# A change to a kernel

A Trainium2 kernel in raw Bass. Each change is traced through the code before it is run; then its result is given, and at the end why.

## The reference

~~~python
import numpy as np
import jax
import jax.numpy as jnp
def _softmax(x, axis=-1):
    return jax.nn.softmax(x, axis=axis)
def _gelu(x):
    return jax.nn.gelu(x, approximate=True)
def _silu(x):
    return jax.nn.silu(x)
def _sigmoid(x):
    return jax.nn.sigmoid(x)
def _layernorm(x, axis=-1, eps=1e-05):
    m = jnp.mean(x, axis=axis, keepdims=True)
    v = jnp.var(x, axis=axis, keepdims=True)
    return (x - m) / jnp.sqrt(v + eps)
def _scatter_add(tgt, idx, src, axis=0):
    return tgt.at[idx].add(src)
def _segment_sum(src, seg, n):
    return jax.ops.segment_sum(src, seg, n)
kernel_name = 'mk_adj_resnorm_d2_adj_r2_4facb4'
def setup_inputs(seed: int=0):
    np.random.seed(seed)
    _w = jnp.asarray
    def _rec_inputs():
        import jax
        import jax.numpy as jnp
        _gk = jax.random.key(seed)
        x = -0.0005207 + 1.001 * jax.random.normal(jax.random.fold_in(_gk, 1), (4096, 128), jnp.float32)
        _w = (1.0 + jnp.arange(4096, dtype=jnp.float32)) ** (-0.5)
        _w = _w / _w.mean()
        _pij = jnp.clip(0.000976562 * _w[:, None] * _w[None, :], 0.0, 1.0)
        _a = jax.random.uniform(jax.random.fold_in(_gk, 2), (4096, 4096)) < _pij
        adj = _a.astype(jnp.int32)
        return (x, adj)
    x, adj = _rec_inputs()
    def _L0_gnn_setup():
        import jax, jax.numpy as jnp
        import numpy as np
        N, D = (8192, 128)
        key = jax.random.key(seed)
        k1, k2 = jax.random.split(key)
        x = jax.random.normal(k1, (N, D), dtype=jnp.float32)
        adj = jax.random.randint(k2, (N, N), 0, 2, dtype=jnp.int32)
        return {'x': x, 'adj': adj}
    _L0_gnn_all = _L0_gnn_setup()
    _L0_gnn_in = {k: v for k, v in _L0_gnn_all.items() if k in ()}
    del _L0_gnn_all
    def _L1_gnn_setup():
        import jax, jax.numpy as jnp
        import numpy as np
        N = 4096
        D_IN = 128
        D_HID = 128
        D_OUT = 128
        key = jax.random.key(seed)
        k_x, k_a, k0, k1, k2, k3 = jax.random.split(key, 6)
        x = jax.random.normal(k_x, (N, D_IN), dtype=jnp.float32)
        adj_matrix = jax.random.randint(k_a, (N, N), 0, 2, dtype=jnp.int32)
        s0 = 1.0 / np.sqrt(D_IN)
        s1 = 1.0 / np.sqrt(D_HID)
        w_self_0 = jax.random.uniform(k0, (D_HID, D_IN), jnp.float32, -s0, s0)
        w_neigh_0 = jax.random.uniform(k1, (D_HID, D_IN), jnp.float32, -s0, s0)
        w_self_1 = jax.random.uniform(k2, (D_OUT, D_HID), jnp.float32, -s1, s1)
        w_neigh_1 = jax.random.uniform(k3, (D_OUT, D_HID), jnp.float32, -s1, s1)
        return {'x': x, 'adj_matrix': adj_matrix, 'w_self_0': w_self_0, 'w_neigh_0': w_neigh_0, 'w_self_1': w_self_1, 'w_neigh_1': w_neigh_1}
    _L1_gnn_all = _L1_gnn_setup()
    _L1_gnn_in = {k: v for k, v in _L1_gnn_all.items() if k in ('w_self_0', 'w_neigh_0', 'w_self_1', 'w_neigh_1')}
    del _L1_gnn_all
    return {'x': x, 'adj': adj, 'L1_gnn_w_self_0': _L1_gnn_in['w_self_0'], 'L1_gnn_w_neigh_0': _L1_gnn_in['w_neigh_0'], 'L1_gnn_w_self_1': _L1_gnn_in['w_self_1'], 'L1_gnn_w_neigh_1': _L1_gnn_in['w_neigh_1']}
def reference(x, adj, L1_gnn_w_self_0, L1_gnn_w_neigh_0, L1_gnn_w_self_1, L1_gnn_w_neigh_1):
    import jax
    import jax.numpy as jnp
    def _L0_gnn_ref(x, adj):
        import jax, jax.numpy as jnp
        import numpy as np
        N, D = (8192, 128)
        a = adj.astype(x.dtype)
        return x + jnp.matmul(a, x)
    def _L1_gnn_ref(x, adj_matrix, w_self_0, w_neigh_0, w_self_1, w_neigh_1):
        import jax, jax.numpy as jnp
        import numpy as np
        N = 4096
        D_IN = 128
        D_HID = 128
        D_OUT = 128
        A = adj_matrix.astype(x.dtype)
        def layer(h, w_self, w_neigh):
            neigh = A @ h
            return jax.nn.relu(h @ w_self.T + neigh @ w_neigh.T)
        h = layer(x, w_self_0, w_neigh_0)
        return layer(h, w_self_1, w_neigh_1)
    x = _layernorm(x + _L0_gnn_ref(x, adj), axis=-1)
    x = _layernorm(x + _L1_gnn_ref(x, adj, L1_gnn_w_self_0, L1_gnn_w_neigh_0, L1_gnn_w_self_1, L1_gnn_w_neigh_1), axis=-1)
    return x
_drawn_inputs = setup_inputs
def setup_inputs(seed=0):
    import zlib
    import numpy as np
    out = dict(_drawn_inputs(seed))
    spreads = {}
    factors = {}
    for name, (base, spread) in spreads.items():
        noise = np.random.default_rng([zlib.crc32(name.encode()), seed]).standard_normal(out[name].shape)
        drawn = base * np.exp(spread * noise) if base else spread * noise
        out[name] = jnp.asarray(drawn.astype(out[name].dtype))
    for name, factor in factors.items():
        out[name] = (out[name] * factor).astype(out[name].dtype)
    return out
~~~

## The kernel

This version passes the check below.

~~~python
from contextlib import ExitStack
import concourse.bass as bass
from concourse import mybir
F32 = mybir.dt.float32
F16 = mybir.dt.float16
BF16 = mybir.dt.bfloat16
F8 = mybir.dt.float8e4
I32 = mybir.dt.int32
U32 = mybir.dt.uint32
ALU = mybir.AluOpType
ACT = mybir.ActivationFunctionType
AX = mybir.AxisListType
P = 128
N = 4096
D = 128
TILES = N // P
GT = 4
GW = GT * P
GROUPS = N // GW
CHUNKS = TILES // GT
CW = GT * GW
NCHUNK = GROUPS * CHUNKS
SLOTS = 3
HELD = 4
EPS = 1e-5
SPLIT_EXP = 14
EXP_MASK = 0x7F800000
EXP_ONE = 1 << 23
def held_schedule():
    order = [(g, j) for last in range(GROUPS) for g in range(HELD) for j in range(GROUPS)
             if max(g, j) == last]
    order.sort(key=lambda b: (max(b), 0 if b[1] < max(b) else 1, b[0], b[1]))
    at, n = {}, 0
    for s in range(1, GROUPS):
        for c in range(1, CHUNKS, 2):
            if n < len(order):
                g, j = order[n]
                if g < s and (j < s - 1 or (j == s - 1 and c >= 5)):
                    at[(s, c)] = order[n]
                    n += 1
    return at, sorted(order[n:])
def graph_layers(nc, x, adj_t, wn0, wn0_t, ws0_t, w1_t, x1_dram, out):
    held_at, held_rest = held_schedule()
    held_first, held_last = {}, {}
    for b in [held_at[k] for k in sorted(held_at)] + held_rest:
        held_first.setdefault(b[0], b)
        held_last[b[0]] = b
    with ExitStack() as ctx:
        def sb(name, shape, dt):
            return ctx.enter_context(nc.sbuf_tensor(name, shape, dt))
        def sem(name):
            return ctx.enter_context(nc.semaphore(name))
        a8 = sb("a8", [P, GROUPS, TILES, GW], F8)
        stage = sb("stage", [P, SLOTS, CW], I32)
        xparts = sb("xparts", [P, TILES, 2 * D], F16)
        gparts = sb("gparts", [P, TILES, 2 * D], F16)
        rows = sb("rows", [P, TILES, D], F32)
        turned = sb("turned", [P, GW], F32)
        junk = sb("junk", [P, CW // 2], BF16)
        wn0t_sb = sb("wn0t_sb", [P, D], F32)
        ws0t_sb = sb("ws0t_sb", [P, D], F32)
        w1t_sb = sb("w1t_sb", [P, 2 * D], F32)
        ident = sb("ident", [P, P], F32)
        ones = sb("ones", [P, P], F32)
        peaks = sb("peaks", [P, 16], F32)
        bound = sb("bound", [P, 4], F32)
        brow = sb("brow", [P, 4], F32)
        clamped = sb("clamped", [P, 4], F32)
        expo = sb("expo", [P, 4], I32)
        scale = sb("scale", [P, 4], F32)
        inv = sb("inv", [P, 4], F32)
        two_sx = sb("two_sx", [P, 1], F32)
        eps_sx = sb("eps_sx", [P, 1], F32)
        eps_t = sb("eps_t", [P, 1], F32)
        stats = sb("stats", [P, GT, 6], F32)
        mv = sb("mv", [P, GT, 2], F32)
        std = sb("std", [P, GT], F32)
        rstd = sb("rstd", [P, GT], F32)
        widest = sb("widest", [P, NCHUNK], F32)
        ps = ctx.enter_context(nc.psum_tensor("ps", [P, 8, GW], F32))
        sums1 = ps[:, 0:2, :].rearrange("p b (t c) -> p (b t) c", t=2)
        MA, MB = 2, 3
        def acc_bank(g):
            return 4 + g if g < HELD else (0, 1, 4, 5)[g - HELD]
        P3_BANKS = (0, 1, 6, 7)
        g1 = xparts[:].bitcast(F32)
        x_in = [sem(f"x_in{q}") for q in range(4)]
        w_in = sem("w_in")
        adj_in = [sem(f"adj_in{k}") for k in range(SLOTS)]
        consts_ready = sem("consts_ready")
        bound_ready = sem("bound_ready")
        act_chain = sem("act_chain")
        dve_chain = sem("dve_chain")
        peaks_ready = sem("peaks_ready")
        peaks_turned = sem("peaks_turned")
        row_ready = sem("row_ready")
        spread = sem("spread")
        scale_ready = sem("scale_ready")
        x_hi = sem("x_hi")
        x_lo = sem("x_lo")
        cast_done = sem("cast_done")
        checked = sem("checked")
        pass1_done = sem("pass1_done")
        pass1_read = sem("pass1_read")
        var_ready = sem("var_ready")
        std_ready = sem("std_ready")
        x1_ready = sem("x1_ready")
        x1_turned = sem("x1_turned")
        x1t_ready = sem("x1t_ready")
        x1_stored = sem("x1_stored")
        g0_done = sem("g0_done")
        rt_done = sem("rt_done")
        rt_copied = sem("rt_copied")
        g0_hi = sem("g0_hi")
        g0_lo = sem("g0_lo")
        pass2_done = sem("pass2_done")
        h1_summed = sem("h1_summed")
        h1_ready = sem("h1_ready")
        g1u_done = sem("g1u_done")
        g1_copied = sem("g1_copied")
        u_copied = sem("u_copied")
        g1_peak = sem("g1_peak")
        g1_hi = sem("g1_hi")
        g1_lo = sem("g1_lo")
        x1_back = [sem(f"x1_back{h}") for h in range(2)]
        pass3_done = sem("pass3_done")
        pass3_read = sem("pass3_read")
        var3_ready = sem("var3_ready")
        std3_ready = sem("std3_ready")
        out_ready = sem("out_ready")
        out_stored = sem("out_stored")
        by_node = lambda t: t.rearrange("(n p) d -> p n d", p=P)
        x_nodes, x1_nodes, out_nodes = by_node(x), by_node(x1_dram), by_node(out)
        block = ctx.enter_context(nc.Block())
        @block.sync
        def _(sp):
            q = TILES // 4
            for k in range(4):
                sp.dma_start(rows[:, k * q:(k + 1) * q, :], x_nodes[:, k * q:(k + 1) * q, :]).then_inc(x_in[k], 16)
            sp.dma_start(turned[:, 0:D], wn0).then_inc(w_in, 16)
            sp.dma_start(wn0t_sb[:], wn0_t).then_inc(w_in, 16)
            sp.dma_start(ws0t_sb[:], ws0_t).then_inc(w_in, 16)
            sp.dma_start(w1t_sb[:], w1_t).then_inc(w_in, 16)
            for n in range(SLOTS):
                sp.dma_start(stage[:, n, :], adj_t[n]).then_inc(adj_in[n], 16)
            rounds = (NCHUNK - SLOTS) // SLOTS
            with sp.Fori(0, rounds) as r:
                for k in range(SLOTS):
                    sp.wait_ge(cast_done, r * SLOTS + (k + 1))
                    sp.wait_ge(checked, r * SLOTS + (k + 1))
                    sp.dma_start(stage[:, k, :], adj_t[bass.ds(r * SLOTS + (SLOTS + k), 1)].rearrange("o p c -> p (o c)")
                                 ).then_inc(adj_in[k], 16)
            for n in range(SLOTS + rounds * SLOTS, NCHUNK):
                sp.wait_ge(cast_done, n - SLOTS + 1)
                sp.wait_ge(checked, n - SLOTS + 1)
                sp.dma_start(stage[:, n % SLOTS, :], adj_t[n]).then_inc(adj_in[n % SLOTS], 16)
            half = TILES // 2
            for h in range(2):
                sp.wait_ge(g1_hi, GROUPS // 2 * (h + 1))
                sp.wait_ge(g1_lo, GROUPS // 2 * (h + 1))
                sp.wait_ge(x1_stored, 16 * GROUPS)
                sp.dma_start(g1[:, h * half:(h + 1) * half, :], x1_nodes[:, h * half:(h + 1) * half, :]
                             ).then_inc(x1_back[h], 16)
            stores = 0
            for t in range(TILES):
                if t % GT == GT - 1 and t < TILES - GT:
                    sp.wait_ge(out_ready, t + 1)
                    sp.dma_start(out_nodes[:, t + 1 - GT:t + 1, :], rows[:, t + 1 - GT:t + 1, :]).then_inc(out_stored, 16)
                    stores += 1
                elif t >= TILES - GT:
                    sp.wait_ge(out_ready, t + 1)
                    sp.dma_start(out_nodes[:, t:t + 1, :], rows[:, t:t + 1, :]).then_inc(out_stored, 16)
                    stores += 1
            sp.wait_ge(out_stored, 16 * stores)
        @block.gpsimd
        def _(pool):
            nc.gpsimd.memset(ident[:], 0.0).then_inc(consts_ready, 1)
            nc.gpsimd.memset(ones[:], 1.0).then_inc(consts_ready, 1)
            nc.gpsimd.memset(eps_t[:], EPS).then_inc(consts_ready, 1)
            pool.wait_ge(consts_ready, 3)
            nc.gpsimd.affine_select(out=ident[:], in_=ident[:], compare_op=ALU.not_equal, fill=1.0, base=0,
                                    pattern=[[-1, P]], channel_multiplier=1).then_inc(consts_ready, 1)
        @block.scalar
        def _(act):
            act.wait_ge(w_in, 16 * 4)
            nc.scalar.activation(turned[:, D:2 * D], turned[:, 0:D], ACT.Square, accum_out=peaks[:, 15:16]).then_inc(act_chain, 1)
            act.wait_ge(act_chain, 1)
            nc.scalar.activation(bound[:, 1:2], peaks[:, 15:16], ACT.Sqrt, scale=float(D)).then_inc(bound_ready, 1)
            def cast(n):
                act.wait_ge(adj_in[n % SLOTS], 16 * (n // SLOTS + 1))
                g, c = divmod(n, CHUNKS)
                nc.scalar.activation(a8[:, g, c * GT:(c + 1) * GT, :],
                                     stage[:, n % SLOTS, :].rearrange("p (t i) -> p t i", t=GT),
                                     ACT.Copy, saturate=False).then_inc(cast_done, 1)
            def group_std(s):
                act.wait_ge(var_ready, s + 1)
                nc.scalar.activation(std[:], mv[:, :, 1], ACT.Sqrt, bias=eps_sx[:]).then_inc(std_ready, 1)
            def copy_x1t(s):
                act.wait_ge(x1_turned, s + 1)
                nc.scalar.activation(turned[:], ps[:, MA, :], ACT.Copy).then_inc(x1t_ready, 1)
                act.wait_ge(x1_ready, s + 1)
                act.dma_start(x1_nodes[:, s * GT:(s + 1) * GT, :], rows[:, s * GT:(s + 1) * GT, :]).then_inc(x1_stored, 16)
            def split_g0(s):
                act.wait_ge(g0_done, s + 1)
                nc.scalar.activation(gparts[:, s * GT:(s + 1) * GT, 0:D], ps[:, MB, :].rearrange("p (t d) -> p t d", t=GT),
                                     ACT.Copy, scale=scale[:, 1:2]).then_inc(g0_hi, 1)
            def copy_rt(s):
                act.wait_ge(rt_done, s + 1)
                act.wait_ge(x1_stored, 16 * (s + 1))
                nc.scalar.activation(rows[:, s * GT:(s + 1) * GT, :].rearrange("p t d -> p (t d)"), ps[:, MA, :],
                                     ACT.Copy).then_inc(rt_copied, 1)
            def split_x(c):
                nc.scalar.activation(xparts[:, c * GT:(c + 1) * GT, 0:D], rows[:, c * GT:(c + 1) * GT, :],
                                     ACT.Copy, scale=scale[:, 0:1]).then_inc(x_hi, 1)
            for s in range(GROUPS):
                for c in range(CHUNKS):
                    cast(s * CHUNKS + c)
                    if s == 0:
                        if c == 0:
                            act.wait_ge(scale_ready, 1)
                        split_x(c)
                    elif c == 0:
                        group_std(s - 1)
                    elif c == 1:
                        copy_x1t(s - 1)
                    elif c == 3:
                        split_g0(s - 1)
                        copy_rt(s - 1)
            group_std(GROUPS - 1)
            copy_x1t(GROUPS - 1)
            split_g0(GROUPS - 1)
            copy_rt(GROUPS - 1)
            for g in range(GROUPS):
                act.wait_ge(h1_summed, g + 1)
                if g == 0:
                    act.wait_ge(rt_done, GROUPS)
                else:
                    act.wait_ge(g1u_done, g)
                nc.scalar.activation(turned[:], rows[:, g * GT:(g + 1) * GT, :].rearrange("p t d -> p (t d)"),
                                     ACT.Relu).then_inc(h1_ready, 1)
                act.wait_ge(g1u_done, g + 1)
                nc.scalar.activation(g1[:, g * GT:(g + 1) * GT, :], ps[:, MA, :].rearrange("p (t d) -> p t d", t=GT),
                                     ACT.Copy).then_inc(g1_copied, 1)
                act.wait_ge(h1_ready, g + 1)
                nc.scalar.activation(rows[:, g * GT:(g + 1) * GT, :], ps[:, MB, :].rearrange("p (t d) -> p t d", t=GT),
                                     ACT.Copy).then_inc(u_copied, 1)
            act.wait_ge(scale_ready, 2)
            act.wait_ge(pass2_done, GROUPS)
            act.wait_ge(g1_copied, GROUPS)
            for g in range(GROUPS):
                nc.scalar.activation(gparts[:, g * GT:(g + 1) * GT, 0:D], g1[:, g * GT:(g + 1) * GT, :],
                                     ACT.Copy, scale=scale[:, 2:3]).then_inc(g1_hi, 1)
            for t in range(TILES):
                act.wait_ge(var3_ready, t + 1)
                nc.scalar.activation(std[:, 0:1], mv[:, 0, 1:2], ACT.Sqrt, bias=eps_t[:]).then_inc(std3_ready, 1)
        @block.tensor
        def _(pe):
            def turn_peaks(cols, banks_free):
                for sem_, value in banks_free:
                    pe.wait_ge(sem_, value)
                for k, col in enumerate(cols):
                    mm = pe.matmul(ps[0:1, MA, k * P:(k + 1) * P], bound[:, col:col + 1], ident[:], start=True, stop=True)
                mm.then_inc(peaks_turned, 1)
            def spread_peaks(count, n):
                pe.wait_ge(row_ready, n)
                pe.matmul(ps[:, MB, 0:count], ones[0:1, :], brow[0:1, 0:count], start=True, stop=True).then_inc(spread, 1)
            def pass1_chunk(s, c):
                pe.wait_ge(cast_done, s * CHUNKS + c + 1)
                if s == 0:
                    pe.wait_ge(x_lo, c + 1)
                elif c == 0:
                    pe.wait_ge(pass1_read, s)
                for j in range(c * GT, (c + 1) * GT):
                    for t in range(GT):
                        mm = pe.matmul(sums1[:, t, :], a8[:, s, j, t * P:(t + 1) * P], xparts[:, j, :],
                                       start=(j == 0 and t % 2 == 0), stop=(j == TILES - 1), skip_group_check=True)
                if c == CHUNKS - 1:
                    mm.then_inc(pass1_done, 1)
            def turn_x1(s):
                pe.wait_ge(x1_ready, s + 1)
                if s >= 1:
                    pe.wait_ge(rt_copied, s)
                for t in range(GT):
                    mm = pe.transpose(ps[:, MA, t * P:(t + 1) * P], rows[:, s * GT + t, :], ident[:])
                mm.then_inc(x1_turned, 1)
            def small_products0(s):
                pe.wait_ge(x1t_ready, s + 1)
                if s >= 1:
                    pe.wait_ge(g0_lo, s)
                for t in range(GT):
                    mm = pe.matmul(ps[:, MB, t * P:(t + 1) * P], turned[:, t * P:(t + 1) * P], wn0t_sb[:],
                                   start=True, stop=True)
                mm.then_inc(g0_done, 1)
                pe.matmul(ps[:, MA, :], ws0t_sb[:], turned[:], start=True, stop=True).then_inc(rt_done, 1)
            def pass2_block(g, jg):
                pe.wait_ge(g0_lo, jg + 1)
                first = held_first[g] == (g, jg) if g < HELD else jg == 0
                last = held_last[g] == (g, jg) if g < HELD else jg == GROUPS - 1
                for j in range(jg * GT, (jg + 1) * GT):
                    for part in range(2):
                        mm = pe.matmul(ps[:, acc_bank(g), :], gparts[:, j, part * D:(part + 1) * D], a8[:, g, j, :],
                                       start=(first and j == jg * GT and part == 0),
                                       stop=(last and j == jg * GT + GT - 1 and part == 1))
                if last:
                    mm.then_inc(pass2_done, 1)
            def small_products1(g):
                pe.wait_ge(h1_ready, g + 1)
                if g == 0:
                    pe.wait_ge(rt_copied, GROUPS)
                else:
                    pe.wait_ge(u_copied, g)
                for part, bank in enumerate((MA, MB)):
                    for t in range(GT):
                        mm = pe.matmul(ps[:, bank, t * P:(t + 1) * P], turned[:, t * P:(t + 1) * P],
                                       w1t_sb[:, part * D:(part + 1) * D], start=True, stop=True)
                mm.then_inc(g1u_done, 1)
            pe.wait_ge(consts_ready, 4)
            pe.wait_ge(w_in, 16 * 4)
            turn_peaks((0, 1), [(peaks_ready, 1), (bound_ready, 1)])
            spread_peaks(2, 1)
            for s in range(GROUPS):
                for c in range(CHUNKS):
                    pass1_chunk(s, c)
                    if s and c == 0:
                        turn_x1(s - 1)
                    if s and c == 2:
                        small_products0(s - 1)
                    if (s, c) in held_at:
                        pass2_block(*held_at[(s, c)])
            first_rest = [b for b in held_rest if b[1] < GROUPS - 1]
            last_rest = [b for b in held_rest if b[1] == GROUPS - 1]
            half = len(first_rest) // 2
            for b in first_rest[:half]:
                pass2_block(*b)
            turn_x1(GROUPS - 1)
            for b in first_rest[half:]:
                pass2_block(*b)
            small_products0(GROUPS - 1)
            for g, jg in last_rest:
                pass2_block(g, jg)
                if g >= 1:
                    small_products1(g - 1)
            for g in range(HELD, GROUPS):
                if g >= HELD + 2:
                    pe.wait_ge(h1_summed, g - HELD - 2 + 1)
                else:
                    pe.wait_ge(pass1_read, GROUPS)
                for jg in range(GROUPS):
                    pass2_block(g, jg)
                small_products1(g - 1)
            small_products1(GROUPS - 1)
            turn_peaks((2,), [(peaks_ready, 2), (g1_copied, GROUPS)])
            pe.wait_ge(u_copied, GROUPS)
            spread_peaks(1, 2)
            for t in range(TILES):
                bank = P3_BANKS[t % 4]
                if t >= 4:
                    pe.wait_ge(pass3_read, t - 3)
                else:
                    pe.wait_ge(h1_summed, GROUPS)
                for j in range(TILES):
                    if t == 0 and j % GT == 0:
                        pe.wait_ge(g1_lo, j // GT + 1)
                    mm = pe.matmul(ps[:, bank, 0:2 * D], a8[:, t // GT, j, (t % GT) * P:(t % GT + 1) * P], gparts[:, j, :],
                                   start=(j == 0), stop=(j == TILES - 1))
                mm.then_inc(pass3_done, 1)
        @block.vector
        def _(dve):
            steps = [0]
            def link(ins):
                steps[0] += 1
                ins.then_inc(dve_chain, 1)
                dve.wait_ge(dve_chain, steps[0])
            def make_scales(first, count, n):
                dve.wait_ge(peaks_turned, n)
                nc.vector.tensor_reduce(brow[0:1, 0:count], ps[0:1, MA, 0:count * P].rearrange("p (k i) -> p k i", k=count),
                                        AX.X, ALU.max).then_inc(row_ready, 1)
                dve.wait_ge(spread, n)
                cols = slice(first, first + count)
                link(nc.vector.tensor_scalar(clamped[:, cols], ps[:, MB, 0:count], 2.0 ** -36, 2.0 ** 100, ALU.max, ALU.min))
                link(nc.vector.tensor_scalar(expo[:, cols], clamped[:, cols].bitcast(I32), EXP_MASK, None, ALU.bitwise_and))
                link(nc.vector.tensor_scalar(inv[:, cols].bitcast(I32), expo[:, cols], float(SPLIT_EXP * EXP_ONE), None,
                                             ALU.subtract))
                link(nc.vector.tensor_scalar(scale[:, cols].bitcast(I32), expo[:, cols], -1.0,
                                             float((2 * 127 + SPLIT_EXP) * EXP_ONE), ALU.mult, ALU.add))
            def check_range(n):
                dve.wait_ge(adj_in[n % SLOTS], 16 * (n // SLOTS + 1))
                if n:
                    dve.wait_ge(checked, n)
                v = stage[:, n % SLOTS, :].bitcast(U32)
                nc.vector.tensor_tensor_reduce(junk[:], v[:, 0:CW // 2], v[:, CW // 2:CW], 1.0, 0.0, ALU.add, ALU.max,
                                               widest[:, n:n + 1]).then_inc(checked, 1)
            def norm_stats(s):
                r = rows[:, s * GT:(s + 1) * GT, :]
                dve.wait_ge(pass1_done, s + 1)
                link(nc.vector.scalar_tensor_tensor(r, r, two_sx[:], sums1[:, :, 0:D], ALU.mult, ALU.add))
                nc.vector.tensor_tensor(r, r, sums1[:, :, D:2 * D], ALU.add).then_inc(pass1_read, 1)
                dve.wait_ge(pass1_read, s + 1)
                for t in range(GT):
                    ins = nc.vector.bn_stats(stats[:, t, :], rows[:, s * GT + t, :])
                link(ins)
                for t in range(GT):
                    ins = nc.vector.bn_aggr(mv[:, t, :], stats[:, t, :])
                ins.then_inc(var_ready, 1)
            def normalize(s):
                dve.wait_ge(std_ready, s + 1)
                link(nc.vector.reciprocal(rstd[:], std[:]))
                for t in range(GT):
                    r = rows[:, s * GT + t, :]
                    ins = nc.vector.tensor_scalar(r, r, mv[:, t, 0:1], rstd[:, t:t + 1], ALU.subtract, ALU.mult)
                ins.then_inc(x1_ready, 1)
            def split_g0_lo(s):
                dve.wait_ge(g0_hi, s + 1)
                tiles = slice(s * GT, (s + 1) * GT)
                nc.vector.scalar_tensor_tensor(gparts[:, tiles, D:2 * D], ps[:, MB, :].rearrange("p (t d) -> p t d", t=GT),
                                               scale[:, 1:2], gparts[:, tiles, 0:D], ALU.mult, ALU.subtract
                                               ).then_inc(g0_lo, 1)
            for q in range(4):
                dve.wait_ge(x_in[q], 16)
                ins = nc.vector.tensor_reduce(peaks[:, q:q + 1], rows[:, 8 * q:8 * (q + 1), :], AX.XY, ALU.max,
                                              apply_absolute_value=True)
            link(ins)
            nc.vector.tensor_reduce(bound[:, 0:1], peaks[:, 0:4], AX.X, ALU.max).then_inc(peaks_ready, 1)
            make_scales(0, 2, 1)
            nc.vector.tensor_scalar(two_sx[:], scale[:, 0:1], 2.0, None, ALU.mult)
            nc.vector.tensor_scalar(eps_sx[:], scale[:, 0:1], scale[:, 0:1], EPS, ALU.mult, ALU.mult
                                    ).then_inc(scale_ready, 1)
            for s in range(GROUPS):
                for c in range(CHUNKS):
                    if s == 0:
                        dve.wait_ge(x_hi, c + 1)
                        tiles = slice(c * GT, (c + 1) * GT)
                        nc.vector.scalar_tensor_tensor(xparts[:, tiles, D:2 * D], rows[:, tiles, :], scale[:, 0:1],
                                                       xparts[:, tiles, 0:D], ALU.mult, ALU.subtract).then_inc(x_lo, 1)
                    elif c == 0:
                        norm_stats(s - 1)
                    elif c == 1:
                        normalize(s - 1)
                    elif c == 4:
                        split_g0_lo(s - 1)
                    check_range(s * CHUNKS + c)
            norm_stats(GROUPS - 1)
            normalize(GROUPS - 1)
            split_g0_lo(GROUPS - 1)
            for g in range(GROUPS):
                dve.wait_ge(pass2_done, g + 1)
                dve.wait_ge(rt_copied, g + 1)
                r = rows[:, g * GT:(g + 1) * GT, :].rearrange("p t d -> p (t d)")
                nc.vector.scalar_tensor_tensor(r, ps[:, acc_bank(g), :], inv[:, 1:2], r, ALU.mult, ALU.add
                                               ).then_inc(h1_summed, 1)
                dve.wait_ge(g1_copied, g + 1)
                nc.vector.tensor_reduce(peaks[:, g:g + 1], g1[:, g * GT:(g + 1) * GT, :], AX.XY, ALU.max,
                                        apply_absolute_value=True).then_inc(g1_peak, 1)
            dve.wait_ge(g1_peak, GROUPS)
            nc.vector.tensor_reduce(bound[:, 2:3], peaks[:, 0:GROUPS], AX.X, ALU.max).then_inc(peaks_ready, 1)
            make_scales(2, 1, 2)
            nc.vector.memset(peaks[:, 15:16], 0.0).then_inc(scale_ready, 1)
            for g in range(GROUPS):
                dve.wait_ge(g1_hi, g + 1)
                tiles = slice(g * GT, (g + 1) * GT)
                nc.vector.scalar_tensor_tensor(gparts[:, tiles, D:2 * D], g1[:, tiles, :], scale[:, 2:3],
                                               gparts[:, tiles, 0:D], ALU.mult, ALU.subtract).then_inc(g1_lo, 1)
            for t in range(TILES):
                r = rows[:, t, :]
                bank = P3_BANKS[t % 4]
                dve.wait_ge(pass3_done, t + 1)
                dve.wait_ge(u_copied, t // GT + 1)
                link(nc.vector.scalar_tensor_tensor(r, ps[:, bank, 0:D], inv[:, 2:3], r, ALU.mult, ALU.add))
                nc.vector.scalar_tensor_tensor(r, ps[:, bank, D:2 * D], inv[:, 2:3], r, ALU.mult, ALU.add
                                               ).then_inc(pass3_read, 1)
                dve.wait_ge(pass3_read, t + 1)
                dve.wait_ge(x1_back[t // (TILES // 2)], 16)
                link(nc.vector.scalar_tensor_tensor(r, r, 0.0, g1[:, t, :], ALU.max, ALU.add))
                link(nc.vector.bn_stats(stats[:, 0, :], r))
                nc.vector.bn_aggr(mv[:, 0, :], stats[:, 0, :]).then_inc(var3_ready, 1)
                dve.wait_ge(std3_ready, t + 1)
                link(nc.vector.reciprocal(rstd[:, 0:1], std[:, 0:1]))
                nc.vector.tensor_scalar(r, r, mv[:, 0, 0:1], rstd[:, 0:1], ALU.subtract, ALU.mult).then_inc(out_ready, 1)
def kernel(x, adj, L1_gnn_w_self_0, L1_gnn_w_neigh_0, L1_gnn_w_self_1, L1_gnn_w_neigh_1):
    import numpy as np
    import concourse.bacc as bacc
    from concourse.bass_utils import run_bass_kernel_spmd
    adj_t = np.ascontiguousarray(
        np.asarray(adj).reshape(GROUPS, GW, CHUNKS, GT, P).transpose(0, 2, 4, 3, 1)).reshape(NCHUNK, P, CW)
    wn1_t, ws1_t = np.asarray(L1_gnn_w_neigh_1).T, np.asarray(L1_gnn_w_self_1).T
    arrays = {
        "in_x": np.ascontiguousarray(x),
        "in_adj_t": adj_t,
        "in_wn0": np.ascontiguousarray(L1_gnn_w_neigh_0),
        "in_wn0_t": np.ascontiguousarray(np.asarray(L1_gnn_w_neigh_0).T),
        "in_ws0_t": np.ascontiguousarray(np.asarray(L1_gnn_w_self_0).T),
        "in_w1_t": np.ascontiguousarray(np.concatenate([wn1_t, ws1_t], axis=1)),
    }
    nc = bacc.Bacc("TRN2", target_bir_lowering=False, num_devices=1)
    aps = [nc.dram_tensor(k, a.shape, mybir.dt.from_np(a.dtype), kind="ExternalInput").ap() for k, a in arrays.items()]
    x1_dram = nc.dram_tensor("x1_dram", (N, D), F32, kind="Internal").ap()
    out = nc.dram_tensor("out_0", (N, D), F32, kind="ExternalOutput").ap()
    graph_layers(nc, *aps, x1_dram, out)
    r = run_bass_kernel_spmd(nc, [arrays], core_ids=[0])
    return r.results[0]["out_0"]
~~~

## The check

Each version is built for the chip and then run in the instruction-level simulator with its race detector on. The run must end, and the outputs must be finite and agree with the reference within bounds. A version can fail by a data race, a semaphore race, a deadlock, NaN or inf, wrong values, a read of memory that it has not written, or a refusal by the build. The simulator fills memory that was never written with NaN and refuses most reads of bytes that still belong to an earlier tile.

## Change 1, to the kernel above

~~~diff
--- before.py
+++ after.py
@@ -21,8 +21,10 @@
 CW = GT * GW
 NCHUNK = GROUPS * CHUNKS
 SLOTS = 3
-HELD = 4
+HELD = 5
+ACT_TILES = 3
 EPS = 1e-5
+C_STATS, C_STD, C_NORM, C_TURN, C_COPY, C_SMALL, C_SPLIT, C_SELF, C_COPY_RT = 0, 1, 1, 1, 2, 3, 4, 5, 6
 SPLIT_EXP = 14
 EXP_MASK = 0x7F800000
 EXP_ONE = 1 << 23
@@ -32,10 +34,10 @@
     order.sort(key=lambda b: (max(b), 0 if b[1] < max(b) else 1, b[0], b[1]))
     at, n = {}, 0
     for s in range(1, GROUPS):
-        for c in range(1, CHUNKS, 2):
+        for c in range(CHUNKS):
             if n < len(order):
                 g, j = order[n]
-                if g < s and (j < s - 1 or (j == s - 1 and c >= 5)):
+                if g < s and (j < s - 1 or (j == s - 1 and c > C_SPLIT)):
                     at[(s, c)] = order[n]
                     n += 1
     return at, sorted(order[n:])
@@ -69,20 +71,24 @@
         expo = sb("expo", [P, 4], I32)
         scale = sb("scale", [P, 4], F32)
         inv = sb("inv", [P, 4], F32)
-        two_sx = sb("two_sx", [P, 1], F32)
-        eps_sx = sb("eps_sx", [P, 1], F32)
-        eps_t = sb("eps_t", [P, 1], F32)
+        cols = sb("cols", [P, 4], F32)
+        two_sx = cols[:, 0:1]
+        eps_sx = cols[:, 1:2]
+        eps4_sx = cols[:, 2:3]
+        eps4 = cols[:, 3:4]
         stats = sb("stats", [P, GT, 6], F32)
         mv = sb("mv", [P, GT, 2], F32)
+        std2 = sb("std2", [P, GT], F32)
+        quot = sb("quot", [P, GT], F32)
         std = sb("std", [P, GT], F32)
         rstd = sb("rstd", [P, GT], F32)
         widest = sb("widest", [P, NCHUNK], F32)
         ps = ctx.enter_context(nc.psum_tensor("ps", [P, 8, GW], F32))
         sums1 = ps[:, 0:2, :].rearrange("p b (t c) -> p (b t) c", t=2)
-        MA, MB = 2, 3
+        MA, MB = 2, 1
         def acc_bank(g):
-            return 4 + g if g < HELD else (0, 1, 4, 5)[g - HELD]
-        P3_BANKS = (0, 1, 6, 7)
+            return 3 + g if g < HELD else (0, 3, 4)[g - HELD]
+        P3_BANKS = (5, 6, 7, 0)
         g1 = xparts[:].bitcast(F32)
         x_in = [sem(f"x_in{q}") for q in range(4)]
         w_in = sem("w_in")
@@ -98,7 +104,8 @@
         scale_ready = sem("scale_ready")
         x_hi = sem("x_hi")
         x_lo = sem("x_lo")
-        cast_done = sem("cast_done")
+        cast_act = sem("cast_act")
+        cast_dve = sem("cast_dve")
         checked = sem("checked")
         pass1_done = sem("pass1_done")
         pass1_read = sem("pass1_read")
@@ -146,12 +153,14 @@
             rounds = (NCHUNK - SLOTS) // SLOTS
             with sp.Fori(0, rounds) as r:
                 for k in range(SLOTS):
-                    sp.wait_ge(cast_done, r * SLOTS + (k + 1))
+                    sp.wait_ge(cast_act, r * SLOTS + (k + 1))
+                    sp.wait_ge(cast_dve, r * SLOTS + (k + 1))
                     sp.wait_ge(checked, r * SLOTS + (k + 1))
                     sp.dma_start(stage[:, k, :], adj_t[bass.ds(r * SLOTS + (SLOTS + k), 1)].rearrange("o p c -> p (o c)")
                                  ).then_inc(adj_in[k], 16)
             for n in range(SLOTS + rounds * SLOTS, NCHUNK):
-                sp.wait_ge(cast_done, n - SLOTS + 1)
+                sp.wait_ge(cast_act, n - SLOTS + 1)
+                sp.wait_ge(cast_dve, n - SLOTS + 1)
                 sp.wait_ge(checked, n - SLOTS + 1)
                 sp.dma_start(stage[:, n % SLOTS, :], adj_t[n]).then_inc(adj_in[n % SLOTS], 16)
             half = TILES // 2
@@ -176,7 +185,7 @@
         def _(pool):
             nc.gpsimd.memset(ident[:], 0.0).then_inc(consts_ready, 1)
             nc.gpsimd.memset(ones[:], 1.0).then_inc(consts_ready, 1)
-            nc.gpsimd.memset(eps_t[:], EPS).then_inc(consts_ready, 1)
+            nc.gpsimd.memset(eps4, 4 * EPS).then_inc(consts_ready, 1)
             pool.wait_ge(consts_ready, 3)
             nc.gpsimd.affine_select(out=ident[:], in_=ident[:], compare_op=ALU.not_equal, fill=1.0, base=0,
                                     pattern=[[-1, P]], channel_multiplier=1).then_inc(consts_ready, 1)
@@ -189,12 +198,12 @@
             def cast(n):
                 act.wait_ge(adj_in[n % SLOTS], 16 * (n // SLOTS + 1))
                 g, c = divmod(n, CHUNKS)
-                nc.scalar.activation(a8[:, g, c * GT:(c + 1) * GT, :],
-                                     stage[:, n % SLOTS, :].rearrange("p (t i) -> p t i", t=GT),
-                                     ACT.Copy, saturate=False).then_inc(cast_done, 1)
+                nc.scalar.activation(a8[:, g, c * GT:c * GT + ACT_TILES, :],
+                                     stage[:, n % SLOTS, 0:ACT_TILES * GW].rearrange("p (t i) -> p t i", t=ACT_TILES),
+                                     ACT.Copy, saturate=False).then_inc(cast_act, 1)
             def group_std(s):
                 act.wait_ge(var_ready, s + 1)
-                nc.scalar.activation(std[:], mv[:, :, 1], ACT.Sqrt, bias=eps_sx[:]).then_inc(std_ready, 1)
+                nc.scalar.activation(std2[:], mv[:, :, 1], ACT.Sqrt, bias=eps4_sx, scale=4.0).then_inc(std_ready, 1)
             def copy_x1t(s):
                 act.wait_ge(x1_turned, s + 1)
                 nc.scalar.activation(turned[:], ps[:, MA, :], ACT.Copy).then_inc(x1t_ready, 1)
@@ -212,20 +221,25 @@
             def split_x(c):
                 nc.scalar.activation(xparts[:, c * GT:(c + 1) * GT, 0:D], rows[:, c * GT:(c + 1) * GT, :],
                                      ACT.Copy, scale=scale[:, 0:1]).then_inc(x_hi, 1)
+            for n in range(SLOTS):
+                cast(n)
+            act.wait_ge(scale_ready, 1)
             for s in range(GROUPS):
                 for c in range(CHUNKS):
-                    cast(s * CHUNKS + c)
                     if s == 0:
-                        if c == 0:
-                            act.wait_ge(scale_ready, 1)
                         split_x(c)
-                    elif c == 0:
-                        group_std(s - 1)
-                    elif c == 1:
-                        copy_x1t(s - 1)
-                    elif c == 3:
-                        split_g0(s - 1)
-                        copy_rt(s - 1)
+                    n = s * CHUNKS + c
+                    if n >= SLOTS:
+                        cast(n)
+                    if s:
+                        if c == C_STD:
+                            group_std(s - 1)
+                        if c == C_COPY:
+                            copy_x1t(s - 1)
+                        if c == C_SPLIT:
+                            split_g0(s - 1)
+                        if c == C_COPY_RT:
+                            copy_rt(s - 1)
             group_std(GROUPS - 1)
             copy_x1t(GROUPS - 1)
             split_g0(GROUPS - 1)
@@ -252,7 +266,7 @@
                                      ACT.Copy, scale=scale[:, 2:3]).then_inc(g1_hi, 1)
             for t in range(TILES):
                 act.wait_ge(var3_ready, t + 1)
-                nc.scalar.activation(std[:, 0:1], mv[:, 0, 1:2], ACT.Sqrt, bias=eps_t[:]).then_inc(std3_ready, 1)
+                nc.scalar.activation(std2[:, 0:1], mv[:, 0, 1:2], ACT.Sqrt, bias=eps4, scale=4.0).then_inc(std3_ready, 1)
         @block.tensor
         def _(pe):
             def turn_peaks(cols, banks_free):
@@ -265,7 +279,8 @@
                 pe.wait_ge(row_ready, n)
                 pe.matmul(ps[:, MB, 0:count], ones[0:1, :], brow[0:1, 0:count], start=True, stop=True).then_inc(spread, 1)
             def pass1_chunk(s, c):
-                pe.wait_ge(cast_done, s * CHUNKS + c + 1)
+                pe.wait_ge(cast_act, s * CHUNKS + c + 1)
+                pe.wait_ge(cast_dve, s * CHUNKS + c + 1)
                 if s == 0:
                     pe.wait_ge(x_lo, c + 1)
                 elif c == 0:
@@ -283,14 +298,14 @@
                 for t in range(GT):
                     mm = pe.transpose(ps[:, MA, t * P:(t + 1) * P], rows[:, s * GT + t, :], ident[:])
                 mm.then_inc(x1_turned, 1)
-            def small_products0(s):
+            def neighbour_product0(s):
                 pe.wait_ge(x1t_ready, s + 1)
-                if s >= 1:
-                    pe.wait_ge(g0_lo, s)
                 for t in range(GT):
-                    mm = pe.matmul(ps[:, MB, t * P:(t + 1) * P], turned[:, t * P:(t + 1) * P], wn0t_sb[:],
+                    mm = pe.matmul(ps[:, MA, t * P:(t + 1) * P], turned[:, t * P:(t + 1) * P], wn0t_sb[:],
                                    start=True, stop=True)
                 mm.then_inc(g0_done, 1)
+            def self_product0(s):
+                pe.wait_ge(g0_lo, s + 1)
                 pe.matmul(ps[:, MA, :], ws0t_sb[:], turned[:], start=True, stop=True).then_inc(rt_done, 1)
             def pass2_block(g, jg):
                 pe.wait_ge(g0_lo, jg + 1)
@@ -321,33 +336,37 @@
             for s in range(GROUPS):
                 for c in range(CHUNKS):
                     pass1_chunk(s, c)
-                    if s and c == 0:
+                    if s and c == C_TURN:
                         turn_x1(s - 1)
-                    if s and c == 2:
-                        small_products0(s - 1)
+                    if s and c == C_SMALL:
+                        neighbour_product0(s - 1)
+                    if s and c == C_SELF:
+                        self_product0(s - 1)
                     if (s, c) in held_at:
                         pass2_block(*held_at[(s, c)])
-            first_rest = [b for b in held_rest if b[1] < GROUPS - 1]
-            last_rest = [b for b in held_rest if b[1] == GROUPS - 1]
-            half = len(first_rest) // 2
-            for b in first_rest[:half]:
+            ready = [b for b in held_rest if b[1] < GROUPS - 1]
+            third = -(-len(ready) // 3)
+            for b in ready[:third]:
                 pass2_block(*b)
             turn_x1(GROUPS - 1)
-            for b in first_rest[half:]:
+            for b in ready[third:2 * third]:
                 pass2_block(*b)
-            small_products0(GROUPS - 1)
-            for g, jg in last_rest:
-                pass2_block(g, jg)
+            neighbour_product0(GROUPS - 1)
+            for b in ready[2 * third:]:
+                pass2_block(*b)
+            self_product0(GROUPS - 1)
+            for g in range(GROUPS):
+                if g < HELD:
+                    pass2_block(g, GROUPS - 1)
+                else:
+                    if g == HELD:
+                        pe.wait_ge(pass1_read, GROUPS)
+                    else:
+                        pe.wait_ge(h1_summed, g - HELD)
+                    for jg in range(GROUPS):
+                        pass2_block(g, jg)
                 if g >= 1:
                     small_products1(g - 1)
-            for g in range(HELD, GROUPS):
-                if g >= HELD + 2:
-                    pe.wait_ge(h1_summed, g - HELD - 2 + 1)
-                else:
-                    pe.wait_ge(pass1_read, GROUPS)
-                for jg in range(GROUPS):
-                    pass2_block(g, jg)
-                small_products1(g - 1)
             small_products1(GROUPS - 1)
             turn_peaks((2,), [(peaks_ready, 2), (g1_copied, GROUPS)])
             pe.wait_ge(u_copied, GROUPS)
@@ -390,10 +409,15 @@
                 v = stage[:, n % SLOTS, :].bitcast(U32)
                 nc.vector.tensor_tensor_reduce(junk[:], v[:, 0:CW // 2], v[:, CW // 2:CW], 1.0, 0.0, ALU.add, ALU.max,
                                                widest[:, n:n + 1]).then_inc(checked, 1)
+            def cast(n):
+                g, c = divmod(n, CHUNKS)
+                dve.wait_ge(adj_in[n % SLOTS], 16 * (n // SLOTS + 1))
+                nc.vector.tensor_copy(a8[:, g, c * GT + ACT_TILES, :], stage[:, n % SLOTS, ACT_TILES * GW:CW],
+                                      saturate=False).then_inc(cast_dve, 1)
             def norm_stats(s):
                 r = rows[:, s * GT:(s + 1) * GT, :]
                 dve.wait_ge(pass1_done, s + 1)
-                link(nc.vector.scalar_tensor_tensor(r, r, two_sx[:], sums1[:, :, 0:D], ALU.mult, ALU.add))
+                link(nc.vector.scalar_tensor_tensor(r, r, two_sx, sums1[:, :, 0:D], ALU.mult, ALU.add))
                 nc.vector.tensor_tensor(r, r, sums1[:, :, D:2 * D], ALU.add).then_inc(pass1_read, 1)
                 dve.wait_ge(pass1_read, s + 1)
                 for t in range(GT):
@@ -402,9 +426,15 @@
                 for t in range(GT):
                     ins = nc.vector.bn_aggr(mv[:, t, :], stats[:, t, :])
                 ins.then_inc(var_ready, 1)
+            def root_step(n, eps):
+                cols = slice(0, n)
+                link(nc.vector.reciprocal(rstd[:, cols], std2[:, cols]))
+                link(nc.vector.scalar_tensor_tensor(quot[:, cols], mv[:, cols, 1], eps, rstd[:, cols], ALU.add, ALU.mult))
+                link(nc.vector.scalar_tensor_tensor(std[:, cols], std2[:, cols], 0.25, quot[:, cols], ALU.mult, ALU.add))
+                link(nc.vector.reciprocal(rstd[:, cols], std[:, cols]))
             def normalize(s):
                 dve.wait_ge(std_ready, s + 1)
-                link(nc.vector.reciprocal(rstd[:], std[:]))
+                root_step(GT, eps_sx)
                 for t in range(GT):
                     r = rows[:, s * GT + t, :]
                     ins = nc.vector.tensor_scalar(r, r, mv[:, t, 0:1], rstd[:, t:t + 1], ALU.subtract, ALU.mult)
@@ -422,9 +452,13 @@
             link(ins)
             nc.vector.tensor_reduce(bound[:, 0:1], peaks[:, 0:4], AX.X, ALU.max).then_inc(peaks_ready, 1)
             make_scales(0, 2, 1)
-            nc.vector.tensor_scalar(two_sx[:], scale[:, 0:1], 2.0, None, ALU.mult)
-            nc.vector.tensor_scalar(eps_sx[:], scale[:, 0:1], scale[:, 0:1], EPS, ALU.mult, ALU.mult
+            nc.vector.tensor_scalar(two_sx, scale[:, 0:1], 2.0, None, ALU.mult)
+            nc.vector.tensor_scalar(eps_sx, scale[:, 0:1], scale[:, 0:1], EPS, ALU.mult, ALU.mult)
+            nc.vector.tensor_scalar(eps4_sx, scale[:, 0:1], scale[:, 0:1], 4 * EPS, ALU.mult, ALU.mult
                                     ).then_inc(scale_ready, 1)
+            for n in range(SLOTS):
+                cast(n)
+                check_range(n)
             for s in range(GROUPS):
                 for c in range(CHUNKS):
                     if s == 0:
@@ -432,13 +466,16 @@
                         tiles = slice(c * GT, (c + 1) * GT)
                         nc.vector.scalar_tensor_tensor(xparts[:, tiles, D:2 * D], rows[:, tiles, :], scale[:, 0:1],
                                                        xparts[:, tiles, 0:D], ALU.mult, ALU.subtract).then_inc(x_lo, 1)
-                    elif c == 0:
+                    n = s * CHUNKS + c
+                    if s and c == C_STATS:
                         norm_stats(s - 1)
-                    elif c == 1:
+                    if n >= SLOTS:
+                        cast(n)
+                        check_range(n)
+                    if s and c == C_NORM:
                         normalize(s - 1)
-                    elif c == 4:
+                    if s and c == C_SPLIT:
                         split_g0_lo(s - 1)
-                    check_range(s * CHUNKS + c)
             norm_stats(GROUPS - 1)
             normalize(GROUPS - 1)
             split_g0_lo(GROUPS - 1)
@@ -474,7 +511,7 @@
                 link(nc.vector.bn_stats(stats[:, 0, :], r))
                 nc.vector.bn_aggr(mv[:, 0, :], stats[:, 0, :]).then_inc(var3_ready, 1)
                 dve.wait_ge(std3_ready, t + 1)
-                link(nc.vector.reciprocal(rstd[:, 0:1], std[:, 0:1]))
+                root_step(1, EPS)
                 nc.vector.tensor_scalar(r, r, mv[:, 0, 0:1], rstd[:, 0:1], ALU.subtract, ALU.mult).then_inc(out_ready, 1)
 def kernel(x, adj, L1_gnn_w_self_0, L1_gnn_w_neigh_0, L1_gnn_w_self_1, L1_gnn_w_neigh_1):
     import numpy as np
~~~

### Trace

1. The diff, hunk by hunk.
- Constants: `HELD` 4→5, new `ACT_TILES = 3`, and the `C_*` chunk positions.
- `held_schedule`: every chunk is a slot, and `j == s - 1` needs `c > C_SPLIT`.
- Buffers: `cols` [P,4] replaces three [P,1] tensors; `std2` and `quot` are added.
- PSUM: `MB` 3→1, accumulators move to banks 3..7 then 0,3,4, and `P3_BANKS` becomes (5,6,7,0).
- Semaphores: `cast_done` becomes `cast_act` and `cast_dve`, with the SP waits doubled.
- Pool: the memset now writes `eps4`.
- ACT: casts three of four tiles, `group_std` writes `std2`, three casts are hoisted, and the helpers are repositioned.
- PE: both cast semaphores are waited, the small products are split into `neighbour_product0` (now into `MA`) and `self_product0`, and the tail is reordered.
- DVE: `cast`, `root_step` and `eps4_sx` are added, and the loop is repositioned.

2. SBUF space, in bytes per partition. `a8` 131072, `stage` 24576, and `xparts`, `gparts`, `rows` 49152 give 204800. `turned` and `junk` add 4096, the weights 2048, `ident` and `ones` 1024: 211968. Small ones: `peaks` 64, six [P,4] tensors 96, `cols` 16, `stats` 96, `mv` 32, four [P,4] roots 64, `widest` 256, together 624. The total is 212592 against about 208 KiB. Rounding each small tensor up to 32 bytes gives 212768, still inside.

3. Does the schedule use a block early? s=1: c=5 takes (0,0); (1,0) is refused as g<s fails. s=2: c=0 (1,0), c=5 (0,1), c=6 (1,1). s=5: c=0 (3,3), c=1..4 (4,0)..(4,3), c=5..7 (0,4),(1,4),(2,4). s=7: c=0 (3,5), c=1 (4,5), c=5..7 (0,6),(1,6),(2,6). The rest is (3,6), (4,6) and the five (g,7). `third` = 1, so (3,6) runs, then the turn, then (4,6), and the third slice is empty. Each `(g, 7)` is `held_last[g]`, so `pass2_done` counts in g order. No block is lost.

4. Staging slots. Chunk n is read by ACT (columns 0:1536), by DVE (1536:2048) and by `check_range`. SP refills slot k after `cast_act`, `cast_dve` and `checked` reach r*3+k+1, so all three readers are covered. The two casts write tiles c*4..c*4+2 and c*4+3, which are disjoint, and `pass1_chunk` waits on both. The hoisted casts 0..2 need only the first three loads. Closed.

5. Deadlock in a middle trip, s=1. ACT: cast 9, `group_std(0)`; cast 10, `copy_x1t(0)`; cast 12, `split_g0(0)`; cast 14, `copy_rt(0)`. PE: chunk 1 then `turn_x1(0)`, chunk 3 then `neighbour_product0(0)`, chunk 5 then `self_product0(0)`. DVE: `norm_stats(0)` at c=0, cast 9 and `normalize(0)` at c=1, cast 12 and `split_g0_lo(0)` at c=4. `x1_turned` needs casts through 9 only, `g0_done` needs casts through 11, and `rt_done` needs cast 13 and `g0_lo`. Each producer comes before its waiter, so no cycle appears.

6. Root step. `std2` = sqrt(4v+4eps) = 2·root. `quot` = (v+eps)/std2 = root/2, and 0.25·std2 = root/2, so `std` = root. The links order each DVE read-after-write. ACT rewrites `std2` only after the next `var_ready`, which follows the linked root steps. `eps4` is a Pool write under `consts_ready`, reaching ACT's late read through PE's wait for 4 and the long chain after it. `eps4_sx` carries `scale_ready`. Correct.

7. Bank 1 as `MB` outside pass 1. The first `spread_peaks` writes columns 0:2. DVE reads them in `make_scales`, and PE's first `sums1` write waits `x_lo` ≥ 1, which is later. `small_products1(0)` waits `h1_ready` ≥ 1, which follows DVE's last `sums1` read. Closed for these uses.

8. Tail banks. g=5 in bank 0 waits `pass1_read` 8. g=6 in bank 3 waits `h1_summed` 1, and g=7 in bank 4 waits 2, matching g=0 and g=1. Pass 3's first four tiles wait `h1_summed` 8, so banks 5,6,7,0 are free. `MB` = 1 is not among them. Closed.

9. Bank 1 within pass 1: who still reads `MB`? The product is now written by `pe.matmul(ps[:, MA, t * P:(t + 1) * P], turned...` into bank 2. `split_g0` and `split_g0_lo` lie between hunks and are untouched: ACT still runs `nc.scalar.activation(gparts[...0:D], ps[:, MB, :]...)` and DVE still reads `ps[:, MB, :]` with `scale[:, 1:2]`. With `MB` = 1 both read a bank that belongs to `sums1 = ps[:, 0:2, :]`, not the product in bank 2.

10. Is that read ordered against PE's writes of bank 1? At s=1, `g0_done` = 1 is raised after chunk 3. PE then enters `pass1_chunk(1, 4)`, waiting `cast_act` ≥ 13 and `cast_dve` ≥ 13. ACT raises `cast_act` to 13 with cast(12), which it issues before `split_g0(0)`. DVE raises `cast_dve` to 13 with its own cast(12), before `split_g0_lo(0)`. So chunk 4's matmuls for t=2 and t=3 write bank 1, all 128 partitions, with nothing holding them behind ACT's read. ACT in turn waits only for `g0_done` 1, which chunk 4 does not have to precede. Chunk 5 is held, because cast(13) comes after the read on ACT; chunk 4 is not. The pair is unordered in both directions. PSUM as the Trainium skill describes it makes this a collision too: TensorE writing and ScalarE reading one bank and quadrant raises an error and can return wrong data.

11. Does the accidental read also give wrong numbers? Bank 1 holds partial aggregation sums of group s for tiles 2 and 3, finite but unrelated to x1·Wn0ᵀ. `gparts` would be wrong and the second layer with it, even if the timing were benign. The memory was written, so no NaN is expected at this read.

12. Weighing: space, slots, schedule, tail banks and root arithmetic close. The first fault met is ACT's `split_g0(0)` on bank 1 against PE's chunk (1,4), with the DVE read behind it. It is unordered in the dependency graph on every schedule, so the race detector should meet it during the run. The wrong `gparts` contents are certain too but would show only at the output comparison. The forecast is a data race, with wrong values as the fallback.

Verdict before the run: it fails with a data race (chance of passing: 2 in 100).

### Result

The version produced NaN or inf.

~~~text
NonfiniteError: gparts has 30665 nonfinite elements, 46.79107666015625%
~~~

## Trying a fix

Step 9 found it: `split_g0` and `split_g0_lo` read `MB`, though the product is in `MA`. The message's 30665 elements are 46.79% of 65536, one 128×512 split; scaled sums likely overflow float16. Both reads need `MA`, which `self_product0` already protects by waiting on `g0_lo`.

~~~diff
--- before.py
+++ after.py
@@ -212,5 +212,5 @@
             def split_g0(s):
                 act.wait_ge(g0_done, s + 1)
-                nc.scalar.activation(gparts[:, s * GT:(s + 1) * GT, 0:D], ps[:, MB, :].rearrange("p (t d) -> p t d", t=GT),
+                nc.scalar.activation(gparts[:, s * GT:(s + 1) * GT, 0:D], ps[:, MA, :].rearrange("p (t d) -> p t d", t=GT),
                                      ACT.Copy, scale=scale[:, 1:2]).then_inc(g0_hi, 1)
             def copy_rt(s):
@@ -443,5 +443,5 @@
                 dve.wait_ge(g0_hi, s + 1)
                 tiles = slice(s * GT, (s + 1) * GT)
-                nc.vector.scalar_tensor_tensor(gparts[:, tiles, D:2 * D], ps[:, MB, :].rearrange("p (t d) -> p t d", t=GT),
+                nc.vector.scalar_tensor_tensor(gparts[:, tiles, D:2 * D], ps[:, MA, :].rearrange("p (t d) -> p t d", t=GT),
                                                scale[:, 1:2], gparts[:, tiles, 0:D], ALU.mult, ALU.subtract
                                                ).then_inc(g0_lo, 1)
~~~

Both splits now read the product in bank 2. ACT follows `g0_done`, DVE follows `g0_hi`, and PE overwrites the bank only after `g0_lo`; the next transpose waits for `rt_copied`. No buffer or semaphore count changes, and no new wait cycle arises. The later bank reuse and pass 3's root step have not yet run on valid data, so a hidden second fault is the remaining risk, a small one. Chance of passing: 91 in 100.

The patched version passed the check.

The run confirms that reading `MA` in both splits ends the nonfinite `gparts` and that the outputs agree with the reference; the patched version was not run on a chip. The patch cures the fault with two bank names, adds no wait and gives up none of the change. The overflow behind the message was only called likely, and neither hunk was tested alone.

## Why change 1 failed

The deciding rule is fp16's limit of 65504, applied to the code's scales. The `sums1` values already carry `scale[:, 0:1]`, 2^12 for a maximum |x| near 5; `scale[:, 1:2]`, also about 2^12, takes an x of 1 to about 2^24. Before the change, writer and readers shared bank 3. A chip would read the wrong data too; the Trainium skill's PSUM page adds a possible collision with chunk 4.

The trace in hindsight. Steps 9 and 10 found the stale `MB` reads, but step 11 called the sums "finite but unrelated" and concluded "no NaN is expected at this read". It took finite input for finite output and did not follow `scale=scale[:, 1:2]` into the F16 `gparts`. `make_scales` uses `SPLIT_EXP = 14`, which sizes each scale so that its own bound lands between 2^14 and 2^15; sums that had already been scaled so overflow under a second such factor.

Step 12 then ranked the race first. The unordered pair of step 10 stands by the printed waits, but the run named no race. Step 12 was also false in saying that the wrong `gparts` contents "would show only at the output comparison": the run stopped at `gparts` itself. Reading `MA` removes that pair from the patched version.

To carry over. When a change moves a product to another PSUM bank, check every reader of the old bank name. Where a stale reader applies a scale into fp16, carry the magnitude of what it really reads through that scale before calling the result merely wrong.
